# A change to a kernel

A Trainium2 kernel in raw Bass. Each change is traced through the code before it is run; then its result is given, and at the end why.

## The inputs

From the reference program:

~~~python
kernel_name = 'mk_flamingo_gated_d1_seqx_r4_7b7fe6'
~~~

The reference program's inputs, by name, type and shape:

~~~text
x: float32 [2, 1024, 256]
ctx_768: float32 [2, 154, 192]
g_xattn: float32 [1]
g_ffn: float32 [1]
L0_xattn_Wq: float32 [256, 1024]
L0_xattn_Wk: float32 [192, 1024]
L0_xattn_Wv: float32 [192, 1024]
L0_xattn_Wo: float32 [1024, 256]
L0_xattn_bo: float32 [256]
L0_ffn_ln_gamma: float32 [256]
L0_ffn_ln_beta: float32 [256]
L0_ffn_router_w: float32 [8, 256]
L0_ffn_gate_up_w: float32 [8, 1024, 256]
L0_ffn_down_w: float32 [8, 256, 512]
~~~

## The kernel

This version passes the check below. Parts that the changes do not touch are left out, as marked.

~~~python
from contextlib import ExitStack
import concourse.bass as bass
from concourse import mybir
ALU = mybir.AluOpType
ACT = mybir.ActivationFunctionType
F32 = mybir.dt.float32
F32R = mybir.dt.float32r
BF16 = mybir.dt.bfloat16
I32 = mybir.dt.int32
U32 = mybir.dt.uint32
U16 = mybir.dt.uint16
AX_X = mybir.AxisListType.X
# ... lines 13 to 16 left out
def at_least(eng, sem, value):
    if not isinstance(value, int) or value > 0:
        eng.wait_ge(sem, value)
def pick(buf, t):
    if isinstance(t, int):
        return buf[:, t, :]
    return buf[:, bass.ds(t, 1), :].rearrange("p a d -> p (a d)")
def pick_cols(buf, t, col, n):
    if isinstance(t, int):
        return buf[:, t, col:col + n]
    return buf[:, bass.ds(t, 1), col:col + n].rearrange("p a d -> p (a d)")
def gated_xattn_moe(nc, x, ctxT, g_x, g_f, Wq, Wk, Wv, Wo, bo, gamma, beta, rwT, guT, dnT, out):
# ... lines 29 to 43 left out
    TPI, GPI = 4, 2
    UPI = UPT * TPI
    NI = NT // TPI
# ... lines 47 to 72 left out
    with ExitStack() as ctx:
# ... lines 74 to 80 left out
        queue = nc.dram_tensor("expert_queue", [E * REG + P, RW], F32)
        s = {}
        for name in ("ones const ctx_in wv_in wq_in wo_in small_in tanh wq_hi wq_lo kp k_hi k_lo vp vdone "
                     "out0 out0_q xf xfT_ps logits lg_read lsh ex chosen pos_ps pos_read row_sb rows_q gated pads_q picked "
# ... lines 85 to 96 left out
        order = sb("order", [P, E], U16)
# ... lines 98 to 118 left out
        def expert_at(sp, rank):
            return sp.value_load(order[0:1, rank:rank + 1] if isinstance(rank, int) else order[0:1, bass.ds(rank, 1)], min_val=0, max_val=E - 1)
# ... lines 121 to 126 left out
        def load_rows(sp, i, p, free=True):
            j = RT * i + p
            r = sp.value_load(table[0:1, 1, bass.ds(j, 1)] if not isinstance(j, int) else table[0:1, 1, j:j + 1], min_val=0, max_val=DUMMY // P)
# ... lines 130 to 151 left out
        with ExitStack() as actx:
# ... lines 153 to 177 left out
            cnt1 = asb("cnt1", [P, E]); cnti = asb("cnti", [P, E], I32); tiles = asb("tiles", [P, E]); key = asb("key", [P, E])
# ... lines 179 to 186 left out
            before = asb("before", [P, P], BF16)
# ... lines 188 to 197 left out
            oT_hi = asb("oT_hi", [P, INNER // P, P], F32R)
            oT_lo = asb("oT_lo", [P, INNER // P, P], F32R)
            probs = [None] * 4
            probs[0] = asb("probs0", [P, PW])
            probs[3] = asb("probs3", [P, PW])
            asb("gap2", [P, GAPS[1]])
            k_hi = asb("k_hi", [P, B, H // 2, 2 * NKB], F32R)
            wq_hi = asb("wq_hi", [P, KD, INNER], F32R)
            rows = asb("rows", [P, 2, TPI, RW])
            zrow = asb("zrow", [P, RW])
            gamma_b = asb("gamma_b", [P, D]); beta_b = asb("beta_b", [P, D])
            psum_row = asb("psum_row", [P, 2, H])
            rsum = asb("rsum", [P, H // 2])
            nmax = asb("nmax", [P, 4, HQ])
            mv = asb("mv", [P, 2, 2, 2]); stat6 = asb("stat6", [P, 2, 2, 6])
            rstd = asb("rstd", [P, 2, 2]); vare = asb("vare", [P, 2, 2])
            asb("gap3", [P, GAPS[2]])
            vdiag[1] = asb("vdiag1", [P, H // HQ, VC])
            with ExitStack() as early:
                wk = early.enter_context(nc.sbuf_tensor("wk", [CK, 2, INNER], F32))
            q_hi[1] = asb("q_hi1", [P, H // 2, GT], F32R)
            xT_hi = asb("xT_hi", [P, KD, GT], F32R)
            xT_lo = asb("xT_lo", [P, KD, GT], F32R)
            wo_lo = asb("wo_lo", [P, INNER // P, D], F32R)
            pT = [asb(f"pT{n}", [P, NBLK, P]) for n in range(2)]
            for n in (1, 2):
                probs[n] = asb(f"probs{n}", [P, PW])
            bo_b = asb("bo_b", [P, D])
            asb("gap4", [P, GAPS[3]])
            with ExitStack() as early:
                wq_raw = early.enter_context(nc.sbuf_tensor("wq_raw", [P, KD, INNER], F32))
            q_lo[1] = asb("q_lo1", [P, H // 2, GT], F32R)
            q_lo[0] = asb("q_lo0", [P, H // 2, GT], F32R)
            wq_lo = asb("wq_lo", [P, KD, INNER], F32R)
            xn = asb("xn", [P, 2, D])
            block = actx.enter_context(nc.Block())
            WARMING = 34
            JOB_SLOT = {0: 0, 1: 1, 2: 2, 4: 3, 5: 4}
            JOB_BANK = [0, 1, 0, 0, 1]
            FIRST_BANK = [0, 1, 0, 1, 0]
            TURN, LOGIT, COUNT = 9, 10, 14
            def count_unit(i):
                return COUNT - 1 if isinstance(i, int) and i == NI - 1 else COUNT
            LG0 = 2 * P
            def tile_at(i, n):
                k, r = divmod(n, TPI)
                return (r // 2) * (SEQ // P) + 2 * (i + k) + r % 2
            def two_tiles(i, b):
                first = b * (SEQ // P) + 2 * (i - 1)
                return x1[:, first:first + 2, :] if isinstance(i, int) else x1[:, bass.ds(first, 2), :]
            zero_keys = ((slice(DH, P), slice(0, NKB)), (slice(0, DH), slice(NKB, 2 * NKB)))
            @block.sync
            def _(sp):
                for b in range(B):
                    sp.dma_start(ctx_pad[:, b, :, P:P + NKB], ctxT[b].rearrange("(c p) k -> p c k", p=CK)).then_inc(s["ctx_in"], 16)
                for m in range(2):
                    half = slice(m * INNER // 2, (m + 1) * INNER // 2)
                    sp.dma_start(wk[:, :, half], Wk.rearrange("(c p) n -> p c n", p=CK)[:, :, half]).then_inc(s["wk_in"][m], 16)
                for n in (0, 2, 1, 3):
                    sp.dma_start(x1[:, 4 * n:4 * n + 4, :], x.rearrange("b (t p) d -> p (b t) d", p=P)[:, 4 * n:4 * n + 4, :]).then_inc(s["x_in"][n], 16)
                    if n == 0:
                        sp.dma_start(wv[:, :, :], Wv.rearrange("(c p) n -> p c n", p=CK)).then_inc(s["wv_in"], 16)
                        sp.dma_start(wq_raw[:, :, :], Wq.rearrange("(c p) n -> p c n", p=P)).then_inc(s["wq_in"], 16)
                for dst, src in ((gx, g_x), (gf, g_f), (bo_b, bo), (gamma_b, gamma), (beta_b, beta)):
                    sp.dma_start(dst[:, :], src.partition_broadcast(P)).then_inc(s["small_in"], 16)
                sp.dma_start(rw[:, :, :], rwT.rearrange("(c p) e -> p c e", p=P)).then_inc(s["small_in"], 16)
                sp.dma_start(wo_raw[:, :, :], Wo.rearrange("(c p) n -> p c n", p=P)).then_inc(s["wo_in"], 16)
                sp.wait_ge(s["zero"], 1)
                sp.dma_start(queue[DUMMY:DUMMY + P, :], zrow[:, :]).then_inc(s["zero_q"], 16)
                sp.dma_start(out[N:N + P, :], zrow[:, 0:D]).then_inc(s["zero_q"], 16)
                def send_output(i):
                    sp.wait_ge(s["out0"], 2 * (i + 1))
                    for b in range(B):
                        dst = out[bass.ds((b * (SEQ // P) + 2 * i) * P, 2 * P), :].rearrange("(t p) d -> p t d", p=P)
                        sp.dma_start(dst, out0[:, 2 * b:2 * b + 2, :]).then_inc(s["out0_q"], 16)
                with sp.Fori(0, NI - 2) as i:
                    send_output(i)
                sp.wait_ge(s["lead"], 1)
                sp.wait_ge(s["scores"][1], UPI * (NI - 1) + 8)
                sp.wait_ge(s["proj"][4], GPI * NI)
# ... lines 278 to 283 stand in the diff
                send_output(NI - 2)
                def load_parts(parts):
                    for rank, n in parts:
                        load_part(sp, rank, expert_at(sp, rank), n)
                sp.wait_ge(s["order"], 1)
                sp.wait_ge(s["scores"][1], UPI * NI)
                load_parts([(1, n) for n in range(3)])
                sp.wait_ge(s["table_a"], 1)
                sp.wait_ge(s["rows_q"], 16 * 2 * (NT - TPI))
                for j in range(UNROLLED):
                    if j + 2 == NA:
                        sp.wait_ge(s["table"], 1)
                        sp.wait_ge(s["rows_q"], 16 * 2 * NT)
                        sp.wait_ge(s["pads_q"], 16 * E)
                        sp.wait_ge(s["zero_q"], 32)
                    load_rows(sp, *divmod(j + 2, RT))
                    if j == 0:
                        sp.wait_ge(s["pv"], UPI * NI)
                    if j == 3:
                        sp.wait_ge(s["y"], NT)
                    if j == COUNT_SLOT + 1:
                        sp.wait_ge(s["pads"], 1)
                        for e in range(E):
                            first = sp.value_load(pad[0:1, e:e + 1], min_val=0, max_val=DUMMY - P)
                            sp.dma_start(queue[bass.ds(first, P), :], zrow[:, :]).then_inc(s["pads_q"], 16)
                    if j == NA - 1:
                        send_output(NI - 1)
                    if j == NA + 1:
                        sp.wait_ge(s["out0_q"], 32 * NI)
                    load_parts(LOADS.get(j, ()))
                with sp.Fori(UNROLLED // RT, LOOPS) as i:
                    for p in range(RT):
                        load_rows(sp, i + (p + 2) // RT, (p + 2) % RT)
                for j in range(RT * LOOPS + 2, MT):
                    load_rows(sp, *divmod(j, RT))
            @block.gpsimd
            def _(pool):
                nc.gpsimd.memset(ones[:, :], 1.0).then_inc(s["ones"], 1)
                nc.gpsimd.memset(ctx_pad[:, :, :, 0:P], 0.0)
                nc.gpsimd.memset(ctx_pad[:, :, :, P + NKB:], 0.0).then_inc(s["const"], 1)
                nc.gpsimd.memset(ident[:, :], 0.0)
                nc.gpsimd.memset(before[:, :], 1.0)
                nc.gpsimd.memset(neg_half[:, :], -0.5)
                nc.gpsimd.memset(eps[:, :], LN_EPS)
                nc.gpsimd.memset(base_cnt[:, :], 0.0)
                nc.gpsimd.iota(token_no[:, :], [[P, NT]], base=0, channel_multiplier=1)
                nc.gpsimd.iota(tie_rank[:, :, :], [[0, TPI], [-1, E]], base=E, channel_multiplier=0, allow_small_or_imprecise_dtypes=True)
                nc.gpsimd.iota(region0[:, :, :], [[0, TPI], [REG, E]], base=0, channel_multiplier=0, allow_small_or_imprecise_dtypes=True)
                nc.gpsimd.drain()
                nc.gpsimd.affine_select(out=ident[:, :], in_=ident[:, :], compare_op=ALU.not_equal, fill=1.0,
                                        base=0, pattern=[[-1, P]], channel_multiplier=1)
                nc.gpsimd.affine_select(out=before[:, :], in_=before[:, :], compare_op=ALU.is_gt, fill=0.0,
                                        base=0, pattern=[[1, P]], channel_multiplier=-1).then_inc(s["const"], 1)
                nc.gpsimd.iota(slot_no[:, :], [[1, MT]], base=0, channel_multiplier=0, allow_small_or_imprecise_dtypes=True)
                nc.gpsimd.iota(expert_no[:, :], [[1, E]], base=0, channel_multiplier=0, allow_small_or_imprecise_dtypes=True)
                def rstd_step(i, par):
                    g = GPI * i + par
                    pool.wait_ge(s["xstat"], g + 1)
                    nc.gpsimd.tensor_tensor(vare[:, par, :], mv[:, par, :, 1], eps[:, 0:2], ALU.add)
                    nc.gpsimd.drain()
                    nc.gpsimd.tensor_tensor(rstd[:, par, :], vare[:, par, :], neg_half[:, 0:2], ALU.pow).then_inc(s["xrstd"], 1)
                nc.gpsimd.drain()
                for half, keys in zero_keys:
                    nc.gpsimd.memset(k_lo[half, :, :, keys].bitcast(F32), 0.0).then_inc(s["k_zero"], 1)
                    nc.gpsimd.drain()
                rstd_step(0, 0)
                rstd_step(0, 1)
                pool.wait_ge(s["tanh"], 1)
                nc.gpsimd.tensor_scalar(bo_b[:, :], bo_b[:, :], tgx[:, 0:1], None, ALU.mult)
                nc.gpsimd.drain()
                def add_bias(i, gl):
                    pool.wait_ge(s["xn"], GPI * i + gl + 1)
                    for j in range(2):
                        tile = pick(x1, tile_at(i, 2 * gl + j))
                        last = nc.gpsimd.tensor_tensor(tile, tile, bo_b[:, :], ALU.add)
                    last.then_inc(s["xres"], 1)
                add_bias(0, 0)
                add_bias(0, 1)
                pool.wait_ge(s["wo_in"], 16)
                for c in range(4):
                    part = slice(2 * c, 2 * c + 2)
                    nc.gpsimd.tensor_copy(wo_hi[:, part, :], wo_raw[:, part, :]).then_inc(s["wo_split"], 1)
                    pool.wait_ge(s["wo_split"], 2 * c + 1)
                    nc.gpsimd.tensor_tensor(wo_lo[:, part, :], wo_raw[:, part, :], wo_hi[:, part, :].bitcast(F32), ALU.subtract).then_inc(s["wo_split"], 1)
                def route_rstd(i, k, b):
                    two = slice(2 * b, 2 * b + 2)
                    pool.wait_ge(s[("stat1", "stat2")[k]][b], i)
                    nc.gpsimd.tensor_tensor(vare_b[:, k, two], mv_b[:, k, two, 1], eps[:, 0:2], ALU.add).then_inc(s["var"][2 * k + b], 1)
                    pool.wait_ge(s["var"][2 * k + b], i)
                    nc.gpsimd.tensor_tensor(rstd_b[:, k, two], vare_b[:, k, two], neg_half[:, 0:2], ALU.pow).then_inc(s["rstd"][2 * k + b], 1)
                def first_norm(i, b):
                    route_rstd(i, 0, b)
                    nc.gpsimd.drain()
                    two, shape = slice(2 * b, 2 * b + 2), [P, 2, D]
                    nc.gpsimd.tensor_tensor(xin[:, two, :], two_tiles(i, b), mv_b[:, 0, two, 0:1].to_broadcast(shape), ALU.subtract)
                    nc.gpsimd.drain()
                    nc.gpsimd.tensor_tensor(xin[:, two, :], xin[:, two, :], rstd_b[:, 0, two].unsqueeze(2).to_broadcast(shape), ALU.mult).then_inc(s["xin"][b], 1)
                def second_norm(i, b):
                    route_rstd(i, 1, b)
                    nc.gpsimd.drain()
                    for j in (2 * b, 2 * b + 1):
                        nc.gpsimd.tensor_scalar(xf[:, j, :], xin[:, j, :], mv_b[:, 1, j, 0:1], rstd_b[:, 1, j:j + 1], ALU.subtract, ALU.mult)
                    nc.gpsimd.drain()
                    two, shape = slice(2 * b, 2 * b + 2), [P, 2, D]
                    nc.gpsimd.tensor_tensor(xf[:, two, :], xf[:, two, :], gamma_b[:, :].unsqueeze(1).to_broadcast(shape), ALU.mult)
                    nc.gpsimd.drain()
                    nc.gpsimd.tensor_tensor(xf[:, two, :], xf[:, two, :], beta_b[:, :].unsqueeze(1).to_broadcast(shape), ALU.add).then_inc(s["xf"], 1)
                def number_tokens(i):
                    of_batch = token_no[:, :].rearrange("p (b t) -> p b t", b=B)
                    first = 2 * (i - 1)
                    of_batch = of_batch[:, :, first:first + 2] if isinstance(i, int) else of_batch[:, :, bass.ds(first, 2)]
                    for k in range(2):
                        last = nc.gpsimd.tensor_copy(rows[:, k, :, D:RW].bitcast(I32).rearrange("p (b t) o -> p b (t o)", b=B), of_batch)
                    last.then_inc(s["rows_made"], 1)
                def gated_rows(i):
                    pool.wait_ge(s["chosen"], i)
                    at_least(pool, s["rows_q"], 16 * 2 * TPI * (i - 1))
                    for k in range(2):
                        for j in range(TPI):
                            if k == 0 and j == 0:
                                nc.gpsimd.tensor_tensor(rows[:, 0, 0, 0:D], xf[:, 0, :], gate[:, 0, 0:1].to_broadcast([P, D]), ALU.mult)
                                continue
# ... lines 406 to 449 stand in the diff
                    pool.wait_ge(s["xq_in"][p % 2], 16 * ((RT // 2) * i + p // 2 + 1))
                    at_least(pool, s["e_idx"], j - 2 * RT + 1 if static else j - RT + 1)
                    nc.gpsimd.tensor_tensor(tok[j % (2 * RT) if static else p][:, :], xq[p % 2][:, D:RW].bitcast(U32), no_offset[:, :],
                                            ALU.add).then_inc(s["e_tok"], 1)
                def scatter_add(i, p):
                    j = RT * i + p
                    static = isinstance(j, int) and j < UNROLLED
                    pool.wait_ge(s["e_ysb"], j + 1)
                    pool.wait_ge(s["e_tok"], j + 1)
                    at_least(pool, s["e_add"], 16 * j)
                    nc.gpsimd.tensor_tensor(to_row[:, :], tok[j % (2 * RT) if static else p][:, :], no_offset[:, :], ALU.add).then_inc(s["e_idx"], 1)
                    nc.gpsimd.drain()
                    nc.gpsimd.indirect_dma_start(out[:, :], bass.IndirectOffsetOnAxis(to_row[:, 0:1], 0), yq[p][:, :], None,
                                                 compute_op=ALU.add).then_inc(s["e_add"], 16)
                pool.wait_ge(s["xq_in"][0], 16)
                nc.gpsimd.memset(no_offset[:, :], 0)
                nc.gpsimd.drain()
                tokens(0, 0)
                tokens(0, 1)
                pool.wait_ge(s["rows_q"], 16 * 2 * TPI * (NI - 2))
                number_tokens(NI - 1)
                nc.gpsimd.drain()
                route_rstd(NI, 0, 0)
                pool.wait_ge(s["gated"], 1)
                send_rows(NI - 1, 0)
                route_rstd(NI, 1, 0)
                pool.wait_ge(s["gated"], 2)
                send_rows(NI - 1, 1)
                split_low_pool(pool, 1, 0)
                split_low_pool(pool, 1, 1)
                pool.wait_ge(s["rows_q"], 16 * 2 * (NT - TPI))
                number_tokens(NI)
                nc.gpsimd.drain()
                route_rstd(NI, 0, 1)
                tokens(0, 2)
                route_rstd(NI, 1, 1)
                pool.wait_ge(s["out0_q"], 32 * (NI - 1))
                pool.wait_ge(s["zero_q"], 32)
                def slot(i, p):
                    if not (isinstance(i, int) and RT * i + p + 2 >= MT):
                        tokens(i + (p + 2) // RT, (p + 2) % RT)
                    scatter_add(i, p)
                scatter_add(0, 0)
                for j in range(1, COUNT_SLOT):
                    slot(*divmod(j, RT))
                pool.wait_ge(s["gated"], 3)
                tokens(*divmod(COUNT_SLOT + 2, RT))
                send_rows(NI, 0)
                tokens(*divmod(COUNT_SLOT + 3, RT))
                pool.wait_ge(s["gated"], 4)
                send_rows(NI, 1)
                scatter_add(*divmod(COUNT_SLOT, RT))
                tokens(*divmod(COUNT_SLOT + 4, RT))
                scatter_add(*divmod(COUNT_SLOT + 1, RT))
                tokens(*divmod(COUNT_SLOT + 5, RT))
                scatter_add(*divmod(COUNT_SLOT + 2, RT))
                scatter_add(*divmod(COUNT_SLOT + 3, RT))
                for j in range(COUNT_SLOT + 4, UNROLLED):
                    if j == NA:
                        pool.wait_ge(s["out0_q"], 32 * NI)
                    slot(*divmod(j, RT))
                with pool.Fori(UNROLLED // RT, LOOPS) as i:
                    for p in range(RT):
                        slot(i, p)
                for j in range(RT * LOOPS, MT):
                    slot(*divmod(j, RT))
                pool.wait_ge(s["e_add"], 16 * MT)
            @block.tensor
            def _(pe):
                pe.wait_ge(s["ones"], 1)
                for _ in range(WARMING):
                    nc.tensor.matmul(M_BANK[1][:, 0:P], ones[:, :], ones[:, :], start=True, stop=True)
                pe.wait_ge(s["ctx_in"], 32)
                for m in range(H // 2):
                    if m % 4 == 0:
                        pe.wait_ge(s["wk_in"][m // 4], 16)
                    if m >= 4:
                        pe.wait_ge(s["k_lo"], m - 3)
                    for c in range(2):
                        last = nc.tensor.matmul(bank[m % 4][:, 0:B * NKB].rearrange("p (b k) -> p b k", b=B),
# ... lines 530 to 532 left out
                def group_job(g, par, k, banks, free):
                    at = M_BANK[banks[k]]
                    free()
                    if k == 0:
                        pe.wait_ge(s["xn"], g + 1)
                        if isinstance(g, int) and g == 0:
# ... lines 539 to 610 left out
                def project_out(i, u):
                    for half in range(2):
                        pe.wait_ge(s["ot_sb"][half], TPI * i + u // UPT)
                    if isinstance(i, int) and TPI * i + u // UPT == 1:
# ... lines 615 to 658 left out
                def slot(i, u):
                    first = isinstance(i, int) and i == 0
                    last = isinstance(i, int) and i == NI - 1
# ... lines 662 to 730 left out
                with pe.Fori(1, NI - 1) as i:
# ... lines 732 to 740 left out
                def rank_of(i, p):
                    j = RT * i + p
                    if isinstance(j, int) and j < 2:
                        return 0
                    return pe.value_load(table[0:1, 0, bass.ds(j, 1)] if not isinstance(j, int) else table[0:1, 0, j:j + 1], min_val=0, max_val=E - 1)
                def weights(part, rank, col, n):
                    if isinstance(rank, int):
# ... lines 748 to 778 left out
                def expert_slot(i, p, more=True):
                    j = RT * i + p
                    static = isinstance(j, int)
# ... lines 782 to 801 left out
                    if more:
# ... lines 803 to 829 left out
                with pe.Fori(UNROLLED // RT, LOOPS) as i:
                    for p in range(RT):
                        expert_slot(i, p)
                for j in range(RT * LOOPS, MT):
                    expert_slot(*divmod(j, RT), more=(j < MT - 1))
# ... lines 835 to 838 left out
            def _(act):
# ... lines 840 to 876 left out
                def slot(i, u):
                    first = isinstance(i, int) and i == 0
                    last = isinstance(i, int) and i == NI - 1
# ... lines 880 to 907 left out
                with act.Fori(1, NI - 1) as i:
# ... lines 909 to 930 left out
                def gated(i, k):
                    act.wait_ge(s["picked"], 2 * (i - NI + 1) + k + 1)
                    act.wait_ge(s["rows_q"], 16 * 2 * TPI * (i - 1))
# ... lines 934 to 939 left out
                def expert_slot(i, p, more=True):
                    j = RT * i + p
                    static = isinstance(j, int)
# ... lines 943 to 949 left out
                    if more:
# ... lines 951 to 974 left out
                with act.Fori(UNROLLED // RT, LOOPS) as i:
                    for p in range(RT):
                        expert_slot(i, p)
                for j in range(RT * LOOPS, MT):
                    expert_slot(*divmod(j, RT), more=(j < MT - 1))
# ... lines 980 to 982 left out
            def _(dve):
# ... lines 984 to 1062 left out
                def first_norm(b):
                    dve.wait_ge(s["rstd"][b], NI)
                    for j in (2 * b, 2 * b + 1):
                        last = v.tensor_scalar(xin[:, j, :], pick(x1, tile_at(NI, j - TPI)), mv_b[:, 0, j, 0:1], rstd_b[:, 0, j:j + 1], ALU.subtract, ALU.mult)
                    last.then_inc(s["xin"][b], 1)
                    v.drain()
                def second_norm(b):
                    dve.wait_ge(s["rstd"][2 + b], NI)
                    dve.wait_ge(s["gated"], 2)
                    for j in (2 * b, 2 * b + 1):
                        v.scalar_tensor_tensor(xf[:, j, :], xin[:, j, :], mv_b[:, 1, j, 0:1], gamma_b[:, :], ALU.subtract, ALU.mult)
                    v.drain()
                    for j in (2 * b, 2 * b + 1):
                        last = v.scalar_tensor_tensor(xf[:, j, :], xf[:, j, :], rstd_b[:, 1, j:j + 1], beta_b[:, :], ALU.mult, ALU.add)
                    last.then_inc(s["xf"], 1)
# ... lines 1078 to 1099 left out
                def choose(i, k):
                    gates = v.tensor_reduce(gate[:, k, :], pr[k][:, :, :], AX_X, ALU.max)
                    if isinstance(i, int) and i >= NI - 1:
# ... lines 1103 to 1128 left out
                def route_step(i, u):
# ... lines 1130 to 1133 left out
                    if isinstance(i, int) and i == NI - 1:
# ... lines 1135 to 1144 left out
                def slot(i, u):
                    first = isinstance(i, int) and i == 0
                    last = isinstance(i, int) and i == NI - 1
# ... lines 1148 to 1227 left out
                with dve.Fori(1, NI - 1) as i:
# ... lines 1229 to 1249 left out
                    then(v.tensor_copy(order[:, :], order_f[:, :])).then_inc(s["order"], 1)
# ... lines 1251 to 1289 left out
                def count_tiles():
                    then(v.tensor_scalar(cnt1[:, :], base_cnt[:, :], float(P - 1), None, ALU.add))
                    tiles_of(cnt1, tiles, 1)
                    then(v.tensor_tensor(left[:, :], tiles[:, :], used[:, :], ALU.subtract))
# ... lines 1294 to 1311 left out
                def expert_slot(i, p, more=True):
                    j = RT * i + p
                    static = isinstance(j, int)
                    hidden_T(*((i - 1, RT - 1) if p == 0 else (i, p - 1)))
                    if static and j == 2:
                        second_norm(1)
# ... lines 1318 to 1324 left out
                    if more:
# ... lines 1326 to 1331 left out
                    if static and j == 1:
                        first_norm(1)
# ... lines 1334 to 1347 left out
                for u in range(UPI):
                    if u == 14:
                        rank_experts()
                        first_norm(0)
# ... lines 1352 to 1364 left out
                second_norm(0)
# ... lines 1366 to 1369 left out
                with dve.Fori(UNROLLED // RT, LOOPS) as i:
                    for p in range(RT):
                        expert_slot(i, p)
                for j in range(RT * LOOPS, MT):
                    expert_slot(*divmod(j, RT), more=(j < MT - 1))
# ... lines 1375 to 1398 left out
~~~

## The check

Each version is built for the chip and then run in the instruction-level simulator with its race detector on. The run must end, and the outputs must be finite and agree with the reference within bounds. A version can fail by a data race, a semaphore race, a deadlock, NaN or inf, wrong values, a read of memory that it has not written, or a refusal by the build. The simulator fills memory that was never written with NaN and refuses most reads of bytes that still belong to an earlier tile.

## Change 1, to the kernel above

~~~diff
--- before.py
+++ after.py
@@ -278,6 +278,7 @@
                 lead_expert = sp.value_load(lead_no[0:1, 0:1], min_val=0, max_val=E - 1)
                 for n in range(3):
                     load_part(sp, 0, lead_expert, n)
+                sp.wait_ge(s["rows_q"], 16 * 2 * TPI * (NI - 2))
                 for p in range(2):
                     r = sp.value_load(lead_row[0:1, p:p + 1], min_val=0, max_val=DUMMY // P)
                     sp.dma_start(xq[p][:, :], queue[bass.ds(r * P, P), :]).then_inc(s["xq_in"][p], 16)
@@ -406,44 +407,46 @@
                             nc.gpsimd.tensor_scalar(rows[:, k, j, 0:D], xf[:, j, :], gate[:, k, j:j + 1], None, ALU.mult)
                     number_tokens(i)
                     nc.gpsimd.drain()
-                def send_rows(i, k):
-                    if k == 0:
+                def send_rows(i, k, tiles=range(TPI)):
+                    if k == 0 and 0 in tiles:
                         pool.wait_ge(s["row_sb"], i)
                         nc.gpsimd.tensor_tensor(row_at[:, :, :], row[:, :, :], no_shift[:, :].unsqueeze(2).to_broadcast([P, 2, TPI]), ALU.add)
                         nc.gpsimd.drain()
-                    for j in range(TPI):
+                    for j in tiles:
                         nc.gpsimd.indirect_dma_start(queue[:, :], bass.IndirectOffsetOnAxis(row_at[:, k, j:j + 1], 0),
                                                      rows[:, k, j, :], None).then_inc(s["rows_q"], 16)
-                def body(i, more=True):
-                    behind = not (isinstance(i, int) and i == 0)
-                    if behind:
-                        first_norm(i, 0)
+                def norms(i, more=True):
+                    sends = i > 1
+                    first_norm(i, 0)
+                    if sends:
+                        send_rows(i - 1, 0, (0, 1))
                     if more:
                         rstd_step(i + 1, 0)
-                    if behind:
-                        first_norm(i, 1)
-                        second_norm(i, 0)
-                        second_norm(i, 1)
-                    if more:
-                        add_bias(i + 1, 0)
-                        rstd_step(i + 1, 1)
-                        add_bias(i + 1, 1)
-                    if behind:
-                        gated_rows(i)
-                body(0)
+                    first_norm(i, 1)
+                    if sends:
+                        send_rows(i - 1, 0, (2, 3))
+                    second_norm(i, 0)
+                    if sends:
+                        send_rows(i - 1, 1, (0, 1))
+                    second_norm(i, 1)
+                    if sends:
+                        send_rows(i - 1, 1, (2, 3))
+                def next_group(i):
+                    add_bias(i + 1, 0)
+                    rstd_step(i + 1, 1)
+                    add_bias(i + 1, 1)
+                rstd_step(1, 0)
+                next_group(0)
                 pool.wait_ge(s["vdone"], B * len(pieces) // 2)
                 nc.gpsimd.drain()
                 nc.gpsimd.memset(zrow[:, 0:D], 0.0)
                 nc.gpsimd.memset(no_shift[:, :], 0)
                 nc.gpsimd.iota(zrow[:, D:RW].bitcast(I32), [[0, 1]], base=N, channel_multiplier=1).then_inc(s["zero"], 1)
-                with pool.Fori(1, NI - 1) as i:
-                    body(i)
-                    for k in range(2):
-                        send_rows(i, k)
-                first_norm(NI - 1, 0)
-                first_norm(NI - 1, 1)
-                second_norm(NI - 1, 0)
-                second_norm(NI - 1, 1)
+                for i in range(1, NI - 1):
+                    norms(i)
+                    next_group(i)
+                    gated_rows(i)
+                norms(NI - 1, more=False)
                 def tokens(i, p):
                     j = RT * i + p
                     static = isinstance(j, int) and j < UNROLLED
~~~

### Trace

1. The hunks.
- Hunk 1, SP: adds `sp.wait_ge(s["rows_q"], 16 * 2 * TPI * (NI - 2))` before the two loads `xq[p] <- queue[r * P ...]`.
- Hunk 2a, Pool: `send_rows` gains `tiles`. The `row_sb` wait and the write of `row_at` run only when `k == 0 and 0 in tiles`.
- Hunk 2b: `body` becomes `norms` and `next_group`. The eight scatters of group i-1 now issue in pairs between the norms of trip i. This touches `rows`, `row_at`, `row`, `queue`, `rows_q` and `row_sb`.
- Hunk 2c: `body(0)` becomes `rstd_step(1, 0)` and `next_group(0)`. `pool.Fori` becomes a Python `range`, and the tail becomes `norms(NI - 1, more=False)`.

2. Constants. x1 is loaded in four parts of four tiles, so NT = 16, and with TPI = 4, NI = 4. The loop runs i = 1, 2. One group of sends adds 16·2·4 = 128 to `rows_q`. `body(0)` was `rstd_step(1, 0)`, `add_bias(1, 0)`, `rstd_step(1, 1)`, `add_bias(1, 1)`, and the new two lines issue the same sequence. `sends = i > 1` is a Python bool, since i is now always an int.

3. The new Pool order.
- Trip 1: `norms(1)` with no sends, `next_group(1)`, `gated_rows(1)`.
- Trip 2: `norms(2)` with the sends of group 1, `next_group(2)`, `gated_rows(2)`.
- Tail: `norms(3)` with the sends of group 2.
- Later code, unchanged: `send_rows(3, ·)` and `send_rows(4, ·)` with the default `range(TPI)`, where `0 in tiles` holds.
Each group 1 to 4 is still sent once, with all eight (k, j) pairs. The final count is 4·128 = 512 = `16 * 2 * NT`, which matches the SP wait.

4. Can `gated_rows` overwrite `rows` while scatters still read it? `gated_rows(2)` has `at_least(pool, s["rows_q"], 16 * 2 * TPI * (i - 1))` = 128. At that point only the eight group 1 scatters have been issued, so 128 means all eight have landed. For i = 1 the value is 0, and `at_least` skips the wait for an int. After the tail, `pool.wait_ge(s["rows_q"], 16 * 2 * TPI * (NI - 2))` = 256 precedes `number_tokens(NI - 1)`. ACT's `gated(3, k)` waits for 256 as well. All three writers are closed by full counts.

5. Can group 2 increments help satisfy the wait for 128, or group 3 increments the wait for 256? Group 2 scatters issue after Pool itself passed the 128 wait in `gated_rows(2)`. Group 3 scatters issue after Pool's own 256 wait. So 128 and 256 are each reached only by the intended DMAs. The new SP wait at 256 sits on a clean boundary.

6. `row_at` rewrite against in-flight scatters that use it as offsets. The write for group 2 comes in `norms(3)`, after the 128 wait. The write for group 3 comes after the 256 wait. Both are ordered behind completion. Within a group, the write is followed by `nc.gpsimd.drain()`, and the later pairs read the same contents with no second write between them. `no_shift` is set before the loop, and drains in `first_norm` follow it.

7. SP's load of `queue`. Before the change, the group 2 sends were issued ahead of `first_norm(NI - 1, 0)`, early enough for the existing waits to imply them. They now issue during `norms(3)`, and the new wait at 256 orders the `xq` loads behind groups 1 and 2. Is there a cycle? Pool reaches `pool.wait_ge(s["xq_in"][0], 16)` only after all group 2 sends have issued. `norms(3)` needs `stat1`, `stat2`, `var` and `row_sb` ≥ 2. SP now holds back `send_output(NI - 2)` slightly longer, while `send_output(0)` and `send_output(1)` come earlier in its stream. The writer of `out0` is left out. On the printed lines, nothing in `norms(3)` waits on SP's later DMAs, so no cycle forms here.

8. The moved read of `row`. The copy `row_at <- row + no_shift` exists so that the producer can reuse the single buffer `row`. `send_rows` increments no semaphore after that copy, so the producer's overwrite for group i+1 must be ordered behind it indirectly.
- Old order: the copy for group i came directly after `gated_rows(i)`, before `first_norm(i + 1, 0)`.
- New order: the copy for group i comes after `first_norm(i + 1, 0)`, which increments `xin[0]`. It comes before `rstd_step(i + 2, 0)`, `first_norm(i + 1, 1)` and both `second_norm` calls, which increment `xf`.
The routing for group i+1 follows the semaphore chain `xf`, `xfT_ps`, `logits`, `chosen`, `pos_ps`, `row_sb`. It starts from the tensor `xf`, which Pool writes in `second_norm(i + 1, b)` after the copy and its drain. A write of `row` for group i+1 depends on that data, so it falls after Pool's read. The writer's lines are left out, and the printed order supports this.

9. Does the wait `row_sb` ≥ i-1 in its new place block something the producer needs? It used to stand right after `gated_rows(i - 1)`, so it now comes later in Pool's stream. Pool has issued a superset of its earlier increments by then, `xin[0]` for trip i among them. A wait moved later on the same engine adds no cycle. The instructions after it were behind it before as well.

10. The consumers of `rows_q` and `rows_made` on other engines. `rows_made` still increments in `number_tokens` in the same place. `rows_q` reaches 128 and 256 later than before, within `norms(2)` and `norms(3)`. A hang would need an engine to wait for 128·(i-1) before producing something that `norms(i)` waits for ahead of the sends, such as `stat1` or `stat2` for trip i. The printed waits are ACT's `gated`, which comes after `picked` and so after `xf` of group 3, and the SP waits at 256, 384 and 512. The DVE `route_step` lines are left out.

11. The tensor `xf` and `gate`. `gated_rows(i)` still reads them before `second_norm(i + 1, ·)` overwrites `xf`, and its drain closes the trip. The scatters read only `rows` and `row_at`, which the norms do not write. They are issued after that drain, so the row data is complete.

12. Static indices. `two_tiles`, `number_tokens` and `pick` each have an int branch, already used by `first_norm(NI - 1, 0)` and `number_tokens(NI - 1)`. For i = 1, `first` = 0 or SEQ//P, and for i = 2 it is two tiles further on, which is in range. No buffer is added. The Pool stream grows by one trip.

13. Weighing. The counts 128, 256, 384 and 512 keep their meaning, and every overwrite of `rows` and `row_at` is behind a full count. The riskiest new access is the SP load from `queue`, which now overlaps the later group 2 scatters. It is closed by the added `sp.wait_ge(s["rows_q"], 16 * 2 * TPI * (NI - 2))`. Next is the delayed read of `row`, closed by its position ahead of `second_norm(i, 0)` and the `xf` increment. The remaining risk is a race or hang in the omitted routing lines. The forecast is a pass.

Verdict before the run: it passes the check (chance of passing: 77 in 100).

### Result

The version passed the check. It also gave the right result on a Trainium2 chip.

## Why change 1 passed

A near version failed with a data race:

~~~text
RaceCondition: Single-core race (core 0)
READ(expert_queue) without proper synchronization with prior op WRITE(expert_queue) that updates s_rows_q to 208, but this READ only waited on s_rows_q >= 160. Both are SDMA packets (numbered per (queue, engine) ring, over the whole run, in the order their producers registered them): prior is packet #12 on SWDGE queue 0 (qPoolDynamic) engine 0; current is packets on HWDGE queue of SP (qSPDynamicHW) engines 0,1,2,3,4,5,6,7,8,9,10,11,12,13,14,15 (#27 on engine 0): different DMA queues, and nothing but a waited semaphore orders packets across queues. Remedy: wait the earlier DMA's semaphore befor [cut]
[cut]
~~~

From that version to this one:

~~~diff
--- before.py
+++ after.py
@@ -279,4 +279,5 @@
                 for n in range(3):
                     load_part(sp, 0, lead_expert, n)
+                sp.wait_ge(s["rows_q"], 16 * 2 * TPI * (NI - 2))
                 for p in range(2):
                     r = sp.value_load(lead_row[0:1, p:p + 1], min_val=0, max_val=DUMMY // P)
~~~

The change moves group 2's eight scatters into `norms(NI - 1, more=False)`, where they issue in pairs between the norms. The exposed access is SP's load of `xq[p]` from `queue[bass.ds(r * P, P), :]`. The rule comes from the Trainium skill (DMA: Bandwidth & Descriptors), and the message agrees: a DMA that reads what an earlier DMA wrote must wait on that DMA's completion semaphore.

With NT = 16 and TPI = 4, NI is 4 and a group adds 128 to `rows_q`. The added `sp.wait_ge(s["rows_q"], 16 * 2 * TPI * (NI - 2))` waits for 256. Pool issues group 3's scatters only after its own wait for 256, so only groups 1 and 2 can fill that count.

The near version lacks only that line. Its read was ordered behind 160, ten scatters, and raced the write that brings `rows_q` to 208, the thirteenth scatter. That is likely the first of `send_rows(i - 1, 1, (0, 1))` in `norms(3)`.

The same loads stand in the original kernel without this wait. There group 2 was sent before `first_norm(NI - 1, 0)`. The chain that ordered the loads behind the scatters' completion, and that supplies the 160, is not wholly in the printed lines.

The trace in hindsight. Step 7 decided it, with step 5 showing that only groups 1 and 2 can fill 256; the near version's race confirms the access ranked riskiest. Step 12 is false where it says the int branch of `pick` is "already used by `first_norm(NI - 1, 0)` and `number_tokens(NI - 1)`": Pool's use of `pick` is in `add_bias`, with an int in `add_bias(0, 0)`. Step 8 is false where it says that `send_rows` increments no semaphore after the copy into `row_at`: each scatter that follows the copy and its drain increments `rows_q` by 16, and it is only the copy itself that carries no increment. Step 7's "early enough for the existing waits to imply them" was a guess, since early issue does not show completion. Steps 7, 8 and 10 rested on left-out lines: the writers of `out0` and `row`, and `route_step`. The pass settles those doubts for this run: no hang, and no race reported on `row`.

To carry over. When DMA writes are moved later in one engine's stream, list every DMA that reads their destination and check that it is still ordered behind the writers' completion, as by a wait for their full semaphore count. Check too that no later DMA on the same semaphore can be issued before that count is reached.
